# A change to a kernel

A Trainium2 kernel in Tile. Each change is traced through the code before it is run; then its result is given, and at the end why.

## The kernel

This version passes the check below. Parts that the changes do not touch are left out, as marked.

~~~python
from contextlib import ExitStack
from types import SimpleNamespace
import numpy as np
import concourse.bass as bass
import concourse.tile as tile
from concourse import mybir
from concourse._compat import with_exitstack
F32 = mybir.dt.float32
R = mybir.dt.float32r
I32 = mybir.dt.int32
U32 = mybir.dt.uint32
AF = mybir.ActivationFunctionType
ALU = mybir.AluOpType
AX = mybir.AxisListType
PSUM = bass.MemoryType.PSUM
DRAM = bass.MemoryType.DRAM
P = 128
B, L, D = 4, 1024, 128
T = B * L
W = 512
NT = T // W
TT = T // P
E, CAP = 8, 640
SLOTS = E * CAP
HID = 341
VW = 168
HCH = ((0, 128), (128, 128), (256, 85))
def _order_heads(w, perm):
    n = w.shape[0]
    return w.reshape(n, 16, 8)[:, :, list(perm)].reshape(n, 128)
def _pad_heads(w, one=0.0):
    n = w.shape[0]
    out = np.full((n, 16, 9), one, np.float32)
    out[:, :, :8] = w.reshape(n, 16, 8)
    return np.concatenate([out.reshape(n, 144), np.zeros((n, VW - 144), np.float32)], 1)
def _chunks(w):
    n = w.shape[0] // 128
    return w.reshape(n, 128, -1).transpose(1, 0, 2).reshape(128, -1)
def _constants():
    i = np.arange(128)
    f32 = np.float32
    cols = {
# ... lines 43 to 49 stand in the diff
        "down8": np.broadcast_to(8 - np.arange(8), (128, 8)),
        "base8": np.broadcast_to(CAP * np.arange(8), (128, 8)),
# ... lines 52 to 59 stand in the diff
        c = np.asarray(c, f32)
        const.append(c)
        at[name] = (n, c.shape[1])
        n += c.shape[1]
    pos = np.arange(L, dtype=f32)
    def angles(freq):
        return (pos[None, :] * freq[:, None].astype(f32)).astype(np.float64)
    a = angles((10000.0 ** (np.arange(0, 8, 2) / 8)).astype(f32))
    rot0 = np.stack(
        [np.tile(np.cos(a), (32, 1)), np.tile(np.concatenate([-np.sin(a), np.sin(a)]), (16, 1))], 1
    )
    half = np.arange(0, 64, 2, dtype=f32)
    inv = (f32(1.0) / (10000.0 ** (half / f32(64)).astype(np.float64)).astype(f32)).astype(f32)
    a = angles(inv)
# ... lines 74 to 82 stand in the diff
    )
    return np.concatenate(const, 1), at, rot0.astype(f32), rot1.astype(f32), rot2.astype(f32)
_EVEN, _ODD = [0, 2, 4, 6], [1, 3, 5, 7]
def _layout(i):
    f = {k: np.asarray(v) for k, v in i.items()}
    const, at, rot0, rot1, rot2 = _constants()
    out = {"const": const, "rot0": rot0, "rot1": rot1, "rot2": rot2}
    out["xT"] = f["L0_attn_x"].reshape(T, D).T
    vecs, where = [], {}
    def vec(name, v):
        v = np.asarray(v)
        where[name] = (sum(x.shape[1] for x in vecs), v.shape[1])
        vecs.append(v)
    col = lambda v: v.reshape(-1, 128).T
    w, bias = f["L0_attn_qkv_w"], f["L0_attn_qkv_b"]
    ab, ba = _EVEN + _ODD, _ODD + _EVEN
    out["l0_wqk"] = np.concatenate(
        [_order_heads(w[:, s : s + 128], p) for s in (0, 128) for p in (ab, ba)], 1
    )
    for n, x in enumerate("qk"):
        for y, p in (("a", ab), ("b", ba)):
            vec(f"l0_b{x}{y}", col(_order_heads(bias[128 * n : 128 * n + 128].reshape(1, 128), p)))
    out["l0_wv"] = _pad_heads(w[:, 256:])
    out["l0_bv"] = _pad_heads(bias[256:].reshape(1, 128), 1.0)
    out["l0_wo"] = f["L0_attn_out_w"]
    vec("l0_bo", col(f["L0_attn_out_b"]))
    out["l0_rw"] = f["L0_ffn_router_w"].T
    out["l0_sg"], out["l0_su"] = f["L0_ffn_sg"], f["L0_ffn_su"]
    out["l0_sd"] = _chunks(f["L0_ffn_sd"])
    out["l0_rg"], out["l0_ru"] = f["L0_ffn_rg"], f["L0_ffn_ru"]
    out["l0_rd"] = np.stack([_chunks(x) for x in f["L0_ffn_rd"]])
    vec("l1_g", col(f["L1_attn_ln_gamma"]))
    vec("l1_b", col(f["L1_attn_ln_beta"]))
    out["l1_wqk"] = np.concatenate([f["L1_attn_Wq"].T, f["L1_attn_Wk"].T], 1)
    vec("l1_bq", col(f["L1_attn_bq"]))
    vec("l1_bk", col(f["L1_attn_bk"]))
    out["l1_wv"] = _pad_heads(f["L1_attn_Wv"].T)
    out["l1_bv"] = _pad_heads(f["L1_attn_bv"].reshape(1, 128), 1.0)
# ... lines 121 to 135 stand in the diff
        b1[:, :HID] = f["L1_ffn_b1"][n].reshape(2, HID)
        vec(f"f1_b1{n}", col(b1))
        vec(f"f1_b2{n}", col(f["L1_ffn_b2"][n]))
    out["f1_wo"] = np.stack([_chunks(x) for x in f["L1_ffn_wo"]])
    out["f1_w1"] = f["L1_ffn_w1"]
    w2 = np.zeros((2, 384, 128), np.float32)
    w2[:, :HID] = f["L1_ffn_w2"]
    out["f1_w2"] = np.stack([_chunks(x) for x in w2])
    vec("l2_g", np.repeat(f["L2_attn_g"].reshape(1, 1), 128, 0))
    uv = f["L2_attn_uv_w"].T
    out["l2_uv"] = np.concatenate([uv, np.roll(uv[:, 512:], 64, 1)], 1)
    for name in ("gamma", "beta"):
        for n in range(2):
            v = f[f"L2_attn_{name}"][n]
            vec(f"l2_{name}{n}", col(v))
            vec(f"l2_{name}{n}t", col(np.roll(v, 64)))
    rel = f["L2_attn_w_rel"]
    out["l2_rel"] = np.concatenate([np.repeat(rel[-1:], 640), rel[::-1]]).reshape(1, -1)
    vec("l2_far", np.repeat(rel[-1:].reshape(1, 1), 128, 0))
    out["l2_ow"] = _chunks(f["L2_attn_o_w"].T)
    vec("l2_rs", col(f["L2_attn_res_scale"]))
    out["l2_rw"] = f["L2_ffn_router_w"].T
    out["l2_rg"], out["l2_ru"] = f["L2_ffn_wg"], f["L2_ffn_wu"]
    out["l2_rd"] = np.stack([_chunks(x) for x in f["L2_ffn_wd"]])
    out["l3_w"] = np.concatenate(
# ... lines 161 to 174 left out
def _bc(ap, axis, n):
    ap = ap.unsqueeze(axis)
    shape = list(ap.shape)
    shape[axis] = n
    return ap.to_broadcast(shape)
def _spread(k, rinv, n, w):
    nc = k.nc
    r = w.tile([P, 4, n, P // n], F32, name="spread_r")
    nc.gpsimd.tensor_copy(
        r.rearrange("p a n m -> p (a n) m"), _bc(rinv, 2, P // n)
    )
    ps = k.misc.tile([P, W], F32, name="misc")
    for i in range(4):
        nc.tensor.transpose(
            ps[:, i * P : (i + 1) * P], r[:, i].rearrange("p n m -> p (n m)"), k.ident
        )
    return ps
def _token_sums(k, sq, sel, n):
    nc = k.nc
    st = k.misc.tile([P, W], F32, name="misc")
    for i in range(4):
        nc.tensor.matmul(
            st[:, i * n : (i + 1) * n], sq[:, i * P : (i + 1) * P], sel, start=True, stop=True
        )
    return st[:, : 4 * n]
def _inv_std(k, sq, eps, w, sel=None, n=1):
    nc = k.nc
    st = _token_sums(k, sq, k.mean[:, 0:1] if sel is None else sel, n)
    r = w.tile([P, 4 * n], F32, name=f"inv{n}")
# ... lines 204 to 221 stand in the diff
    nc = k.nc
    s = w.tile([P, 4, P], F32, name="ln_s")
    nc.gpsimd.tensor_copy(s, _bc(r[:, 4 * t : 4 * t + 4], 2, P))
    ps = k.misc.tile([P, W], F32, name="misc")
    for i in range(4):
        nc.tensor.transpose(ps[:, i * P : (i + 1) * P], s[:, i], k.ident)
    return ps
def _layer_norm(k, second=None):
    nc, tc = k.nc, k.tc
    with tc.tile_pool(name="ln", bufs=3) as w, tc.tile_pool(
        name="ln_ps", bufs=5, space=PSUM
    ) as k.misc, tc.tile_pool(name="ln_st", bufs=1, space=PSUM) as sp:
        st = sp.tile([P, W], F32, name="ln_st")
        for t in range(NT):
            c = slice(t * W, (t + 1) * W)
            mean = k.misc.tile([P, W], F32, name="misc")
            nc.tensor.matmul(mean, k.mean, k.x[:, c], start=True, stop=True)
            nc.vector.tensor_tensor(k.xn[:, c], k.x[:, c], mean, ALU.subtract)
            sq = w.tile([P, W], F32, name="sq")
            nc.scalar.activation(sq, k.xn[:, c], AF.Square)
            for i in range(4):
                nc.tensor.matmul(
                    st[:, 4 * t + i : 4 * t + i + 1],
                    sq[:, i * P : (i + 1) * P],
# ... lines 246 to 250 left out
        nc.scalar.activation(k.inv, k.var, AF.Sqrt, bias=k.eps5)
        nc.vector.reciprocal(k.inv, k.inv)
        if second is not None:
            eps, gamma, beta, dst = second
# ... lines 255 to 274 left out
class _Steps:
    def __init__(self):
        self.queue = []
    def add(self, *gens):
        self.queue += gens
    def step(self):
        while self.queue:
            try:
                next(self.queue[0])
                return
            except StopIteration:
                self.queue.pop(0)
    def until(self, gen):
        while gen in self.queue:
# ... lines 289 to 292 left out
def _project_halves(k, wts, biases, rotary, xin, hl, ps, w, adder=None):
    nc = k.nc
    for part in range(2):
        for h in range(2):
            own = slice(h * W, (h + 1) * W)
# ... lines 298 to 311 left out
            hi, lo = w.tile([P, W], R, name="phi"), w.tile([P, W], R, name="plo")
# ... lines 313 to 321 left out
def _values(k, xin, wv, bv, v, ps):
    nc = k.nc
    for t in range(0, 8, 2):
        vp = ps()
# ... lines 326 to 331 left out
def _weigh(k, v, g, kc, pts, av, cols):
    for j in range(4):
        k.nc.tensor.matmul(
# ... lines 335 to 339 left out
            tile_position=(0, 32 * j),
# ... lines 341 to 359 left out
        o = w.tile([P, W], F32, name="oT")
# ... lines 361 to 364 left out
        nc.tensor.matmul(t, wo, o, start=True, stop=True)
# ... lines 366 to 368 left out
ENGINES = {mybir.EngineType.PE, mybir.EngineType.DVE, mybir.EngineType.Activation}
def _attention0(k, a):
# ... lines 371 to 373 left out
    with ExitStack() as s:
        pool = lambda name, bufs, **kw: s.enter_context(tc.tile_pool(name=name, bufs=bufs, **kw))
        wp = pool("w0", 1)
        wqk, wv, wo = k.load(wp, a["l0_wqk"]), k.load(wp, a["l0_wv"]), k.load(wp, a["l0_wo"])
        rot = k.load(wp, a["rot0"])
        bv = wp.tile([P, VW], F32, name="bv0")
        nc.sync.dma_start(bv, a["l0_bv"].to_broadcast([P, VW]))
        wts = [[wqk[:, (2 * m + n) * P : (2 * m + n + 1) * P] for n in range(2)] for m in range(2)]
# ... lines 382 to 389 left out
        vp, op, w, w1 = pool("v", 2), pool("o", 2), pool("aw", 2), pool("aw1", 1)
        pp = pool("p", 10)
        sp, mp = pool("s", 3, space=PSUM), pool("mx", 2, space=PSUM)
        avp = pool("av", 1, space=PSUM)
        two = lambda: mp.tile([P, 2, W], F32, name="mx")
# ... lines 395 to 399 left out
        def load(n):
            for part, dst in ((1, ks[n % NB]), (0, qs[n % NB])):
                src = _to_heads(k.hl[n // 4][part], n % 4)
                for i in range(2):
                    nc.sync.dma_start(
                        dst[64 * i : 64 * i + 32].bitcast(F32), src[i::2].rearrange("g r t -> r g t")
                    )
            for i in range(2):
                nc.sync.dma_start(
                    qs[n % NB][64 * i + 32 : 64 * i + 34].bitcast(F32),
                    k.zero[0:2].rearrange("p (g t) -> p g t", g=2),
                )
# ... lines 412 to 464 left out
        for _ in prepare(0):
# ... lines 466 to 469 left out
        for _ in _values(k, k.xn, wv, bv, v, two):
            pass
        s.enter_context(tc.manual_schedule(engines=ENGINES))
        most = maxima()
        for _ in range(32 + AHEAD):
            next(most)
        o = waiting = None
        for n in range(16):
# ... lines 478 to 492 left out
            for qh in range(2):
                av = None
                for kc in range(8):
                    pts = []
                    for half in range(2):
# ... lines 498 to 513 left out
                        if waiting is not None:
# ... lines 515 to 517 left out
                    def waiting(half, av=av, v=v, b=b, g=g, qh=qh, kc=kc, pts=pts, o=o):
# ... lines 519 to 537 left out
        for half in range(2):
            waiting(half)
        later.finish()
def _attention1(k, a):
    nc, tc = k.nc, k.tc
    LAG = 3
    with ExitStack() as s:
        pool = lambda name, bufs, **kw: s.enter_context(tc.tile_pool(name=name, bufs=bufs, **kw))
        wp = pool("w1", 1)
        wqk, wv, wo = k.load(wp, a["l1_wqk"]), k.load(wp, a["l1_wv"]), k.load(wp, a["l1_wo"])
# ... lines 548 to 551 left out
        wts = [[wqk[:, m * P : (m + 1) * P]] for m in range(2)]
        biases = [[k.vec("l1_b" + x)] for x in "qk"]
        xp, vp, op, w = pool("xl", 1), pool("v", 2), pool("o", 2), pool("aw", 2)
        hp, pp, ep = pool("heads", 2), pool("p", 18), pool("e", 4)
        big = pool("big", 3, space=PSUM)
        misc = pool("misc", 1, space=PSUM)
        avp = pool("av", 1, space=PSUM)
        two = lambda: big.tile([P, 2, W], F32, name="big")
        one = lambda: misc.tile([P, W], F32, name="misc")
        heads, values = {}, {}
# ... lines 562 to 568 left out
        def load(n):
            q, key = hp.tile([P, L], R, name="q32"), hp.tile([P, L], R, name="k32")
            for part, dst in ((1, key), (0, q)):
                src = _to_heads(k.hl[n // 4][part], n % 4)
                nc.sync.dma_start(dst.bitcast(F32), src.rearrange("h r t -> (h r) t"))
            heads[n] = q, key
        scale = 8.0**-0.5
        funcs = [(AF.Sigmoid, neg_mu), (AF.Exp, 0.0)]
        later = _Steps()
        for _ in prepare(0):
            pass
        load(0)
        s.enter_context(tc.manual_schedule(engines=ENGINES))
        o = None
        turn = 0
        waiting = []
        for n in range(16):
# ... lines 586 to 597 left out
            for qh in range(2):
                first = {}
                av = None
                for x in range(16):
                    kc = x % 8
                    for pair in range(2):
# ... lines 604 to 624 left out
                        if pair == 0 and waiting and (x < LAG or x >= 8 + LAG):
                            waiting.pop(0)()
# ... lines 627 to 646 left out
                    waiting.append(weigh)
        while waiting:
            waiting.pop(0)()
# ... lines 650 to 652 left out
    flat = lambda t: t.rearrange("p t e -> p (t e)")
    inside = k.misc.tile([P, W], F32, name="misc")
    nc.tensor.matmul(inside[:, : TT * E], k.before, flat(mask), start=True, stop=True)
    total = k.misc.tile([P, W], F32, name="misc")
# ... lines 657 to 673 left out
    part = pool.tile([P, E], F32, name="bis_part")
# ... lines 675 to 677 left out
        ps = k.misc.tile([P, W], F32, name="misc")
# ... lines 679 to 690 left out
    left = pool.tile([P, E], F32, name="bis_left")
# ... lines 692 to 700 left out
def _dispatch(k, rw, normed, by_weight, den_eps, keep, rows, buf):
    nc, tc = k.nc, k.tc
    got = []
    with tc.tile_pool(name="rt", bufs=1) as r, tc.tile_pool(name="rtw", bufs=2) as w, tc.tile_pool(
        name="rt_ps", bufs=4, space=PSUM
    ) as k.misc, tc.tile_pool(name="rt_lg", bufs=1, space=PSUM) as lp:
        xtok = rows.tile([P, TT, D], F32, name="xtok")
        for t in range(NT):
            ps = k.misc.tile([P, W], F32, name="misc")
# ... lines 710 to 735 left out
        down = _bc(k.down8, 1, TT)
# ... lines 737 to 771 left out
        for n in range(2):
# ... lines 773 to 780 left out
            back = keep.tile([P, TT], U32, name=f"back{n}")
# ... lines 782 to 797 left out
def _experts(k, wg, wu, wd, buf, res):
    nc, tc = k.nc, k.tc
    CH = CAP // P
    HALF = CAP // 2
    with tc.tile_pool(name="ew", bufs=2) as wp, tc.tile_pool(name="ex", bufs=2) as xp, tc.tile_pool(
        name="eps", bufs=1, space=PSUM
    ) as ps, tc.tile_pool(name="eps2", bufs=1, space=PSUM) as ps2:
        for e in range(E):
# ... lines 806 to 810 left out
            rows = xp.tile([P, CH, D], F32, name="rows")
            src = buf[e * CAP : (e + 1) * CAP, :].rearrange("(c p) d -> p c d", p=P)
            nc.sync.dma_start(rows, src)
            xT = xp.tile([P, CAP], F32, name="xT")
            tp = ps2.tile([P, 2, W], F32, name="rows_ps")
# ... lines 816 to 820 left out
            for f in range(4):
                cols = slice(f * P, (f + 1) * P)
                gp = ps.tile([P, 2, W], F32, name="gp")
                up = ps.tile([P, 2, W], F32, name="up")
                for n in range(2):
                    xs = xT[:, n * HALF : (n + 1) * HALF]
# ... lines 827 to 843 left out
            flat = out.rearrange("p c d -> p (c d)")
            nc.scalar.copy(flat[:, :W], op[:, 0, :])
            nc.scalar.copy(flat[:, W:], op[:, 1, :P])
            dst = res[e * CAP : (e + 1) * CAP, :].rearrange("(c p) d -> p c d", p=P)
            nc.sync.dma_start(dst, out)
def _collect(k, got, res, acc):
    nc, tc = k.nc, k.tc
    with tc.tile_pool(name="cl", bufs=6) as g, tc.tile_pool(name="cl_ps", bufs=2, space=PSUM) as ps:
        for t in range(NT):
            tp = ps.tile([P, W], F32, name="cl_tp")
# ... lines 854 to 873 left out
def _shared(k, a, acc):
    nc, tc = k.nc, k.tc
    with tc.tile_pool(name="sw", bufs=1) as wp, tc.tile_pool(name="sx", bufs=3) as xp, tc.tile_pool(
        name="s_ps", bufs=2, space=PSUM
    ) as ps, tc.tile_pool(name="so_ps", bufs=2, space=PSUM) as po:
        sg, su, sd = (k.load(wp, a["l0_" + n]) for n in ("sg", "su", "sd"))
        for t in range(NT):
            c = slice(t * W, (t + 1) * W)
            out = po.tile([P, W], F32, name="so")
            for f in range(8):
                cols = slice(f * P, (f + 1) * P)
                gp = ps.tile([P, W], F32, name="sgp")
                up = ps.tile([P, W], F32, name="sup")
                nc.tensor.matmul(gp, sg[:, cols], k.xn[:, c], start=True, stop=True)
                nc.tensor.matmul(up, su[:, cols], k.xn[:, c], start=True, stop=True)
                h = xp.tile([P, W], F32, name="sh")
                nc.scalar.activation(h, gp, AF.Silu)
                nc.vector.tensor_tensor(h, h, up, ALU.mult)
                nc.tensor.matmul(
                    out, sd[:, f * D : (f + 1) * D], h, start=f == 0, stop=f == 7
                )
            nc.vector.tensor_tensor(acc[:, c], acc[:, c], out, ALU.add)
            yield
def _together(*gens):
    for _ in range(NT):
        for g in gens:
            next(g)
    for g in reversed(gens):
        next(g, None)
def _layer0(k, a):
    _layer_norm(k)
    with k.tc.tile_pool(name="keep0", bufs=1) as keep:
        rw = k.load(keep, a["l0_rw"])
        with k.tc.tile_pool(name="rows0", bufs=1) as rows:
            got = _dispatch(k, rw, True, False, 0.0, keep, rows, k.buf[0])
# ... lines 909 to 1096 stand in the diff
    _local_layers(k, a)
def _gated(k, a):
    nc, tc = k.nc, k.tc
    S = 128.0
    with ExitStack() as s:
        pool = lambda name, bufs, **kw: s.enter_context(tc.tile_pool(name=name, bufs=bufs, **kw))
        wp = pool("gw", 1)
        uvw = k.load(wp, a["l2_uv"])
        ow = k.load(wp, a["l2_ow"])
        rot = wp.tile([P, 2, L], F32, name="rot2")
        nc.sync.dma_start(rot, a["rot2"])
        near = wp.tile([P, 2, W], F32, name="near")
        rel = a["l2_rel"]
        for j in range(2):
            band = bass.AP(rel.tensor, rel.offset + 256 - P * j, [[1, P], [1, W]])
            nc.sync.dma_start(near[:, j, :], band)
        far = wp.tile([P, 1], F32, name="far")
        nc.vector.tensor_scalar(far, k.vec("l2_far"), S**-0.5, None, ALU.mult)
        bp, kp, w = pool("gb", 2), pool("gk", 2), pool("gt", 2)
        k.big = pool("g_big", 2, space=PSUM)
        k.misc = pool("g_misc", 2, space=PSUM)
        accs = pool("g_acc", 1, space=PSUM)
        norm = wp.tile([P, TT], F32, name="gnorm")
        _unit_var(k, norm, w)
# ... lines 1121 to 1123 left out
        for b in range(B):
# ... lines 1125 to 1127 left out
            for half in range(2):
                own = slice(half * W, (half + 1) * W)
                src = k.xn[:, b * L + half * W : b * L + (half + 1) * W]
                rp = _spread_tile(k, norm, 2 * b + half, w)
# ... lines 1132 to 1135 left out
                    ps = k.big.tile([P, 2, W], F32, name="big")
# ... lines 1137 to 1147 left out
                ps = k.misc.tile([P, W], F32, name="misc")
# ... lines 1149 to 1157 left out
            qk = []
# ... lines 1159 to 1175 left out
            for half in range(2):
                own = slice(half * W, (half + 1) * W)
                kern = kp.tile([P, 8, W], F32, name="gkern")
                for jc in range(8):
                    ps = k.misc.tile([P, W], F32, name="misc")
# ... lines 1181 to 1191 left out
                acc = accs.tile([P, 2, W], F32, name="gacc")
# ... lines 1193 to 1203 left out
                ps = k.misc.tile([P, W], F32, name="misc")
# ... lines 1205 to 1214 left out
def _layer2(k, a):
    _layer_norm(k)
    with k.tc.tile_pool(name="keep2", bufs=1) as keep:
        rw = k.load(keep, a["l2_rw"])
        with k.tc.tile_pool(name="rows2", bufs=1) as rows:
# ... lines 1220 to 1234 left out
def _conv_heads(k, a, wl, q_d, k_d, v_d, b_d):
    nc, tc = k.nc, k.tc
    with tc.tile_pool(name="cv", bufs=2) as cp, tc.tile_pool(name="cvw", bufs=2) as w, tc.tile_pool(
        name="cv_ps", bufs=6, space=PSUM
    ) as k.misc:
        for b in range(B):
            for n, (name, dst) in enumerate((("q", q_d), ("k", k_d), ("v", v_d))):
                xp = cp.tile([P, L + 3], F32, name="cx")
                nc.vector.memset(xp[:, 0:3], 0.0)
                for half in range(2):
                    ps = k.misc.tile([P, W], F32, name="misc")
# ... lines 1246 to 1261 left out
                        sq = w.tile([P, W], F32, name="sq")
# ... lines 1263 to 1275 left out
                ps = k.misc.tile([P, W], F32, name="misc")
# ... lines 1277 to 1282 left out
def _delta_rule(k, q_d, k_d, v_d, b_d, o_d):
    nc, tc = k.nc, k.tc
    CH = 32
    N = L // CH
    HALF = slice(0, 64), slice(64, 128)
    with tc.tile_pool(name="di", bufs=1) as ip, tc.tile_pool(name="dw", bufs=2) as w:
        qc, kc = ip.tile([P, 8, L], F32, name="dq"), ip.tile([P, 8, L], F32, name="dk")
        vc, be = ip.tile([P, 4, L], F32, name="dv"), ip.tile([P, L], F32, name="dbe")
        oc = ip.tile([P, 4, L], F32, name="doc")
        heads = lambda t: t.rearrange("b (h d) t -> (b h) d t", d=8)
# ... lines 1293 to 1320 left out
        sm = ip.tile([P, CH - 1, 4, 8], F32, name="from_unit")
# ... lines 1322 to 1332 left out
        both = ip.tile([P, 2, CH - 1, 4, 8], F32, name="both")
# ... lines 1334 to 1363 left out
def _waves(k, a):
    nc, tc = k.nc, k.tc
    with tc.tile_pool(name="qw", bufs=1) as wp, tc.tile_pool(name="qx", bufs=2) as xp, tc.tile_pool(
        name="q_ps", bufs=3, space=PSUM
    ) as ps, tc.tile_pool(name="qo_ps", bufs=2, space=PSUM) as po:
        w1, w2 = k.load(wp, a["l3_w1"]), k.load(wp, a["l3_w2"])
# ... lines 1370 to 1409 left out
def _delta_out(k, wl, o_d, out):
    nc, tc = k.nc, k.tc
    with tc.tile_pool(name="do", bufs=3) as w, tc.tile_pool(name="do_ps", bufs=6, space=PSUM) as k.misc:
        sel = w.tile([P, 16], F32, name="sel_mean", bufs=1)
# ... lines 1414 to 1418 left out
            sq = w.tile([P, W], F32, name="sq")
# ... lines 1420 to 1422 left out
            ps = k.misc.tile([P, W], F32, name="misc")
# ... lines 1424 to 1427 left out
def _layer3(k, a, out):
    _layer_norm(k)
    with k.tc.tile_pool(name="w3", bufs=1) as wp:
# ... lines 1431 to 1436 left out
def kernel_body(ctx: ExitStack, tc: tile.TileContext, a, out, at, where):
    nc = tc.nc
    k = SimpleNamespace(nc=nc, tc=tc)
    one = ctx.enter_context(tc.tile_pool(name="one", bufs=1))
    dram = ctx.enter_context(tc.tile_pool(name="dram", bufs=1, space=DRAM))
    def load(pool, ap, name=None):
        t = pool.tile(list(ap.shape), F32, name=name or ap.tensor.name + "_sb")
        nc.sync.dma_start(t, ap)
        return t
    k.load = load
# ... lines 1447 to 1450 left out
    k.xn = one.tile([P, T], F32, name="xn")
# ... lines 1452 to 1456 left out
    k.vec = lambda name: vecs[:, where[name][0] : sum(where[name])]
    k.ones = one.tile([P, P], F32, name="ones")
    nc.vector.memset(k.ones, 1.0)
    k.mean = one.tile([P, P], F32, name="mean")
# ... lines 1461 to 1467 left out
    k.var, k.inv = one.tile([P, TT], F32, name="var"), one.tile([P, TT], F32, name="inv")
# ... lines 1469 to 1473 left out
    k.rows = [dram.tile([B, P, L], F32, name="rows_" + n) for n in "qkv"]
    k.rows += [dram.tile([B, 16, L], F32, name="rows_b"), dram.tile([B, P, L], F32, name="rows_o")]
    with tc.tile_pool(name="zero", bufs=1) as zp:
# ... lines 1477 to 1491 left out
    laid, at, where = _layout(inputs)
# ... lines 1493 to 1501 left out
~~~

## The check

Each version is built for the chip and then run in the instruction-level simulator with its race detector on. The run must end, and the outputs must be finite and agree with the reference within bounds. A version can fail by a data race, a semaphore race, a deadlock, NaN or inf, wrong values, a read of memory that it has not written, or a refusal by the build. The simulator fills memory that was never written with NaN and refuses most reads of bytes that still belong to an earlier tile. Tile gives a tile its slot at its first write; tiles of one tag take their slots in the order in which the code first writes them, while other ready work may be reordered; a deadlock over slots is found when the kernel is built.

## Change 1, to the kernel above

~~~diff
--- before.py
+++ after.py
@@ -43,7 +43,6 @@
         "ident": np.eye(128),
         "before": i[:, None] < i[None, :],
         "exch": i[:, None] + i[None, :] == 127,
-        "sel2": i[:, None] // 64 == np.arange(2),
         "odd": i[:, None] // 16 % 2,
         "sel16": i[:, None] // 8 == np.arange(16),
         "unit": np.repeat(np.eye(8).reshape(2, 32), 64, 0),
@@ -52,8 +51,10 @@
         "dump0": SLOTS + 2 * (i[:, None] + 128 * np.arange(TT)),
         "dump1": SLOTS + 2 * (i[:, None] + 128 * np.arange(TT)) + 1,
     }
-    back = 128 + i[:, None] - np.arange(256)[None, :]
+    back = 64 + i[:, None] % 64 - i[None, :]
     cols["band"] = np.where((back >= 0) & (back <= 64), 0.0, -1e30)
+    first = (i[:, None] < 64) & (i[None, :] < 64)
+    cols["band0"] = np.where(first, -1e30, cols["band"])
     const, at = [], {}
     n = 0
     for name, c in cols.items():
@@ -74,9 +75,10 @@
     base = ((half + f32(0.4 * 64)) / f32(1.4 * 64)).astype(np.float64)
     power = ((pos - L // 2) / f32(32)).astype(np.float64)
     scale = (base[:, None] ** power[None, :]).astype(f32).astype(np.float64)
-    c, s = np.tile(np.cos(a), (4, 1)), np.tile(np.concatenate([-np.sin(a), np.sin(a)]), (2, 1))
-    scale = np.tile(scale, (4, 1))
-    rot1 = np.stack([c * scale, s * scale, c / scale, s / scale], 1)
+    c, s = np.tile(np.cos(a), (2, 1)), np.concatenate([-np.sin(a), np.sin(a)])
+    scale = np.tile(scale, (2, 1))
+    rot1 = np.stack([8 * c * scale, 8 * s * scale, c / scale, s / scale])
+    rot1 = rot1.reshape(2, 2, 64, 8, 128).transpose(4, 3, 0, 1, 2)
     a = angles((10000.0 ** (np.arange(64) / 64)).astype(f32))
     rot2 = np.stack(
         [np.tile(np.cos(a), (2, 1)), np.concatenate([-np.sin(a), np.sin(a)])], 1
@@ -121,15 +123,10 @@
     out["l1_wo"] = f["L1_attn_Wo"].T
     vec("l1_bo", col(f["L1_attn_bo"]))
     vec("l1_mu", np.repeat(f["L1_attn_mu"].reshape(1, 1), 128, 0))
-    wqkv = f["L1_ffn_wqkv"]
-    turn = (np.arange(1024).reshape(16, 2, 32)[:, ::-1]).reshape(1024)
-    out["f1_wqkv"] = np.concatenate([wqkv, wqkv[:, :, turn]], 2)
+    out["f1_wqkv"] = f["L1_ffn_wqkv"]
+    q, k = f["L1_ffn_q_scale"], f["L1_ffn_k_scale"]
+    out["f1_s"] = np.concatenate([q, np.roll(q, 32, 1), k, np.roll(k, 32, 1)], 1)
     for n in range(2):
-        q, k = f["L1_ffn_q_scale"][n], f["L1_ffn_k_scale"][n]
-        vec(f"f1_qs{n}", col(np.tile(q, 2)))
-        vec(f"f1_qt{n}", col(np.tile(np.roll(q, 32), 2)))
-        vec(f"f1_ks{n}", col(np.tile(k, 2)))
-        vec(f"f1_kt{n}", col(np.tile(np.roll(k, 32), 2)))
         vec(f"f1_g{n}", col(f["L1_ffn_ln_g"][n]))
         vec(f"f1_b{n}", col(f["L1_ffn_ln_b"][n]))
         b1 = np.zeros((2, 384), np.float32)
@@ -204,18 +201,6 @@
     nc.scalar.activation(r, st, AF.Sqrt, bias=eps)
     nc.vector.reciprocal(r, r)
     return _spread(k, r, n, w)
-def _norm_tile(k, src, dst, eps, w, gamma=None, beta=None):
-    nc = k.nc
-    mean = k.misc.tile([P, W], F32, name="misc")
-    nc.tensor.matmul(mean, k.mean, src, start=True, stop=True)
-    cen = w.tile([P, W], F32, name="cen")
-    nc.vector.tensor_tensor(cen, src, mean, ALU.subtract)
-    sq = w.tile([P, W], F32, name="sq")
-    nc.scalar.activation(sq, cen, AF.Square)
-    r = _inv_std(k, sq, eps, w)
-    nc.vector.tensor_tensor(dst, cen, r, ALU.mult)
-    if gamma is not None:
-        nc.vector.tensor_scalar(dst, dst, gamma, beta, ALU.mult, ALU.add)
 def _flat(t):
     return t.rearrange("p t d -> p (t d)")
 def _spread_tile(k, r, t, w):
@@ -909,188 +894,338 @@
             _attention0(k, a)
         _experts(k, a["l0_rg"], a["l0_ru"], a["l0_rd"], k.buf[0], k.res[0])
         _together(_shared(k, a, k.x), _collect(k, got, k.res[0], k.x))
+class _Slots:
+    def __init__(self):
+        self.now, self.due = 0, {}
+    def after(self, n, fn):
+        self.due.setdefault(self.now + n, []).append(fn)
+    def step(self, fn=None):
+        for f in self.due.pop(self.now, []):
+            f()
+        if fn is not None:
+            fn()
+        self.now += 1
+    def run(self, *lists):
+        order = [((i + 0.5) / len(x), n, i) for n, x in enumerate(lists) for i in range(len(x))]
+        for _, n, i in sorted(order):
+            self.step(lists[n][i])
+def _local_chunk(k, e, n, b, half, prev):
+    nc, line = k.nc, e.line
+    z = SimpleNamespace()
+    wqkv, wo, w1, w2 = e.wts[n]
+    c0 = half * W
+    src = e.y[b] if n else k.xn[:, b * L : (b + 1) * L]
+    def shift(dst, cur, last):
+        nc.sync.dma_start(dst[:64], cur[:64])
+        nc.sync.dma_start(dst[64:, 1:], cur[64:, : W - 1])
+        if half:
+            nc.sync.dma_start(dst[64:, 0:1], last[64:])
+        else:
+            nc.gpsimd.memset(dst[64:, 0:1], 0.0)
+    def begin():
+        z.h = e.hp.tile([P, W], F32, name="lh")
+        shift(z.h, src[:, c0 : c0 + W], src[:, c0 - 1 : c0] if half else None)
+        z.qk = [e.qkp.tile([P, 2 * W], F32, name="lqk") for _ in range(4)]
+        z.n2 = e.sp.tile([P, 4, 16], F32, name="ln2")
+        z.va = e.vp.tile([P, 4, 8, 65], F32, name="lva")
+        nc.gpsimd.memset(z.va[:, :, :, 64:65], 1.0)
+    def project(t, part):
+        ps = e.ps()
+        own = slice(part * W, (part + 1) * W)
+        nc.tensor.matmul(ps, z.h[:, t * P : (t + 1) * P], wqkv[:, own], start=True, stop=True)
+        heads = ps.rearrange("p (h d) -> p h d", d=64)
+        if part == 2:
+            line.after(1, lambda: nc.scalar.copy(z.va[:, t, :, :64], heads))
+            return
+        sq = e.tp.tile([P, W], F32, name="lt")
+        r = [e.tp.tile([P, W], F32, name="lt") for _ in range(2)]
+        def turn():
+            nc.scalar.activation(sq, ps, AF.Square)
+            tab = e.tab[n][:, 4 * half + t, part]
+            nc.vector.tensor_tensor(
+                r[0].rearrange("p (h d) -> p h d", d=64), heads, _bc(tab[:, 0], 1, 8), ALU.mult
+            )
+            y = r[1].rearrange("p (h x d) -> p h x d", x=2, d=32)
+            xs = ps.rearrange("p (h x d) -> p h x d", x=2, d=32)
+            for x in range(2):
+                sel = tab[:, 1, 32 * x : 32 * x + 32]
+                nc.vector.tensor_tensor(y[:, :, x], xs[:, :, 1 - x], _bc(sel, 1, 8), ALU.mult)
+        def add():
+            nc.vector.tensor_reduce(
+                z.n2[:, t, 8 * part : 8 * part + 8],
+                sq.rearrange("p (h d) -> p h d", d=64),
+                AX.X,
+                ALU.add,
+            )
+            nc.gpsimd.tensor_tensor(z.qk[t][:, own], r[0], r[1], ALU.add)
+        line.after(1, turn)
+        line.after(2, add)
+    def front(t, part):
+        def fn():
+            if (t, part) == (0, 0):
+                begin()
+            project(t, part)
+        return fn
+    z.front = [front(t, part) for t in range(4) for part in range(3)]
+    def roots():
+        nc.scalar.activation(z.n2, z.n2, AF.Sqrt)
+        nc.vector.tensor_scalar(z.n2, z.n2, 1e-12, None, ALU.max)
+        nc.vector.reciprocal(z.n2, z.n2)
+        z.qT = e.qp.tile([P, 4, W], F32, name="lqT")
+        z.kT = e.qp.tile([P, 4, 64 + W], F32, name="lkT")
+        z.vs = e.vp.tile([P, 4, 8, 65], F32, name="lvs")
+        if half:
+            nc.sync.dma_start(z.kT[:, :, :64], prev.kT[:, :, W:])
+            nc.sync.dma_start(z.vs[:64, 0], prev.va[64:, 3])
+        else:
+            nc.gpsimd.memset(z.kT[:, :, :64], 0.0)
+            nc.gpsimd.memset(z.vs[:64, 0], 0.0)
+        nc.sync.dma_start(z.vs[:64, 1:], z.va[64:, :3])
+        nc.sync.dma_start(z.vs[64:], z.va[:64])
+        unit(0)
+    def unit(t):
+        for part, eng in ((0, nc.vector), (1, nc.gpsimd)):
+            y = z.qk[t][:, part * W : (part + 1) * W].rearrange("p (h d) -> p h d", d=64)
+            eng.tensor_tensor(y, y, _bc(z.n2[:, t, 8 * part : 8 * part + 8], 2, 64), ALU.mult)
+    def turned(t, part):
+        def fn():
+            if part == 0 and t < 3:
+                unit(t + 1)
+            ps = e.ps()
+            for c in range(4):
+                at = part * W + c * P
+                nc.tensor.transpose(ps[:, c * P : (c + 1) * P], z.qk[t][:, at : at + P], k.ident)
+            dst = z.kT[:, :, 64 + t * P : 64 + (t + 1) * P] if part else z.qT[:, :, t * P : (t + 1) * P]
+            line.after(1, lambda: nc.scalar.copy(dst, ps.rearrange("p (c t) -> p c t", c=4)))
+        return fn
+    z.roots = roots
+    z.turned = [turned(t, part) for t in range(4) for part in range(2)]
+    units = [SimpleNamespace(t=t, g=g) for t in range(4) for g in range(2)]
+    o = {}
+    def scores(u):
+        def fn():
+            ps = e.ps()
+            for hp in range(2):
+                for i in range(2):
+                    at = slice((2 * hp + i) * P, (2 * hp + i + 1) * P)
+                    rows = slice(64 * i, 64 * i + 64)
+                    for x in range(2):
+                        c = u.t * P + 64 * x
+                        nc.tensor.matmul(
+                            ps[64 * x : 64 * x + 64, at],
+                            z.qT[rows, 2 * u.g + hp, c : c + 64],
+                            z.kT[rows, 2 * u.g + hp, c : c + P],
+                            start=True,
+                            stop=True,
+                            tile_position=(64 * i, 64 * x),
+                        )
+            u.s = e.smp.tile([P, 4, P], F32, name="lsm")
+            mx = e.sp.tile([P, 4], F32, name="lmx")
+            def less():
+                band = k.band0 if half == 0 and u.t == 0 else k.band
+                s = ps.rearrange("p (h j) -> p h j", h=4)
+                nc.vector.tensor_tensor(u.s, s, _bc(band, 1, 4), ALU.add)
+                nc.vector.tensor_reduce(mx, u.s, AX.X, ALU.max)
+                nc.vector.tensor_tensor(u.s, u.s, _bc(mx, 2, P), ALU.subtract)
+            line.after(1, less)
+            line.after(2, lambda: nc.scalar.activation(u.s, u.s, AF.Exp))
+        return fn
+    def weights(u):
+        def fn():
+            ps = e.ps()
+            for h in range(4):
+                nc.tensor.transpose(ps[:, h * P : (h + 1) * P], u.s[:, h], k.ident)
+            u.p = e.pp.tile([P, W], F32, name="lpT")
+            line.after(1, lambda: nc.scalar.copy(u.p, ps))
+        return fn
+    def values(u):
+        def fn():
+            ps = e.ps()
+            for h in range(4):
+                for x in range(2):
+                    nc.tensor.matmul(
+                        ps[64 * x : 64 * x + 64, 65 * h : 65 * h + 65],
+                        u.p[:, h * P + 64 * x : h * P + 64 * x + 64],
+                        (z.va if x else z.vs)[:, u.t, 4 * u.g + h],
+                        start=True,
+                        stop=True,
+                        tile_position=(0, 64 * x),
+                    )
+            if u.g == 0:
+                o[u.t] = e.op.tile([P, 8, 64], F32, name="lo")
+            r = e.sp.tile([P, 4], F32, name="lrs")
+            def divide():
+                s = ps[:, :260].rearrange("p (h d) -> p h d", d=65)
+                nc.vector.reciprocal(r, s[:, :, 64])
+                nc.vector.tensor_tensor(
+                    o[u.t][:, 4 * u.g : 4 * u.g + 4], s[:, :, :64], _bc(r, 2, 64), ALU.mult
+                )
+            line.after(1, divide)
+        return fn
+    def gather(t):
+        def fn():
+            if t == 0:
+                z.oT = e.otp.tile([P, 4, W], F32, name="loT")
+            ps = e.ps()
+            y = o[t].rearrange("p h d -> p (h d)")
+            for c in range(4):
+                nc.tensor.transpose(ps[:, c * P : (c + 1) * P], y[:, c * P : (c + 1) * P], k.ident)
+            dst = z.oT[:, :, t * P : (t + 1) * P]
+            line.after(1, lambda: nc.scalar.copy(dst, ps.rearrange("p (c t) -> p c t", c=4)))
+        return fn
+    z.soft = []
+    for i in range(len(units) + 4):
+        if i < 8:
+            z.soft.append(scores(units[i]))
+        if 0 <= i - 1 < 8:
+            z.soft.append(weights(units[i - 1]))
+        if 0 <= i - 2 < 8:
+            z.soft.append(values(units[i - 2]))
+        if i >= 4 and i % 2 == 0:
+            z.soft.append(gather((i - 4) // 2))
+    def down():
+        ps = e.ps()
+        for c in range(4):
+            nc.tensor.matmul(
+                ps, wo[:, c * D : (c + 1) * D], z.oT[:, c], start=c == 0, stop=c == 3
+            )
+        z.x1 = e.xp.tile([P, W], F32, name="lx1")
+        z.h1 = e.hp.tile([P, W], F32, name="lh1")
+        def add():
+            nc.vector.tensor_tensor(z.x1, src[:, c0 : c0 + W], ps, ALU.add)
+            shift(z.h1, z.x1, prev.x1[:, W - 1 :] if half else None)
+        line.after(1, add)
+    def centre():
+        ps = e.ps()
+        nc.tensor.matmul(ps, k.mean, z.h1, start=True, stop=True)
+        z.sq = e.tp.tile([P, W], F32, name="lt")
+        line.after(1, lambda: nc.vector.tensor_tensor(z.h1, z.h1, ps, ALU.subtract))
+        line.after(2, lambda: nc.scalar.activation(z.sq, z.h1, AF.Square))
+    def spread():
+        ps = e.ps()
+        for i in range(4):
+            nc.tensor.matmul(
+                ps[:, i : i + 1], z.sq[:, i * P : (i + 1) * P], k.mean[:, 0:1], start=True, stop=True
+            )
+        z.var = e.sp.tile([P, 4], F32, name="lvar")
+        line.after(1, lambda: nc.vector.tensor_copy(z.var, ps[:, :4]))
+    z.out1 = [down, None, None, None, centre, None, None, spread]
+    def stds():
+        nc.scalar.activation(z.var, z.var, AF.Sqrt, bias=k.eps5)
+        nc.vector.reciprocal(z.var, z.var)
+        z.s = e.tp.tile([P, 4, P], F32, name="lt")
+        nc.gpsimd.tensor_copy(z.s, _bc(z.var, 2, P))
+    def norm():
+        ps = e.ps()
+        for i in range(4):
+            nc.tensor.transpose(ps[:, i * P : (i + 1) * P], z.s[:, i], k.ident)
+        g = k.vec(f"f1_g{n}")
+        line.after(
+            1, lambda: nc.vector.scalar_tensor_tensor(z.h1, z.h1, g, ps, ALU.mult, ALU.mult)
+        )
+        z.hid = []
+    def up(c):
+        c0, m = HCH[c]
+        def fn():
+            ps = [e.ps() for _ in range(2)]
+            for part in range(2):
+                at = part * HID + c0
+                nc.tensor.matmul(ps[part][:m], w1[:, at : at + m], z.h1, start=True, stop=True)
+            ge = e.tp.tile([P, W], F32, name="lt")
+            z.hid.append(ge)
+            b1 = e.b1[n][:m]
+            def gate():
+                nc.scalar.activation(ge[:m], ps[1][:m], AF.Gelu, bias=b1[:, 3 + c : 4 + c])
+            def times():
+                nc.vector.scalar_tensor_tensor(
+                    ge[:m], ps[0][:m], b1[:, c : c + 1], ge[:m], ALU.add, ALU.mult
+                )
+            line.after(1, gate)
+            line.after(2, times)
+        return fn
+    def last():
+        ps = e.ps()
+        for c, (_, m) in enumerate(HCH):
+            nc.tensor.matmul(
+                ps, w2[:m, c * D : (c + 1) * D], z.hid[c][:m], start=c == 0, stop=c == 2
+            )
+        def add():
+            b2 = k.vec(f"f1_b2{n}")
+            if n == 0:
+                nc.vector.scalar_tensor_tensor(
+                    e.y[b][:, c0 : c0 + W], ps, b2, z.x1, ALU.add, ALU.add
+                )
+                return
+            y = e.tp.tile([P, W], F32, name="lt")
+            nc.vector.scalar_tensor_tensor(y, ps, b2, z.x1, ALU.add, ALU.add)
+            acc = k.x[:, b * L + c0 : b * L + c0 + W]
+            nc.gpsimd.tensor_tensor(acc, acc, y, ALU.add)
+        line.after(1, add)
+    z.stds = stds
+    z.out2 = [norm, None, up(0), up(1), up(2), None, None, last]
+    return z
 def _local_layers(k, a):
     nc, tc = k.nc, k.tc
     with ExitStack() as s:
         pool = lambda name, bufs, **kw: s.enter_context(tc.tile_pool(name=name, bufs=bufs, **kw))
+        e = SimpleNamespace(line=_Slots())
         wp = pool("fw", 1)
-        rot = wp.tile([P, 4, L], F32, name="rot1")
-        nc.sync.dma_start(rot, a["rot1"])
-        wts = []
+        names = ("f1_wqkv", "f1_wo", "f1_w1", "f1_w2")
+        e.wts = [[k.load(wp, a[x][n], f"{x}{n}") for x in names] for n in range(2)]
+        e.hp, e.qkp, e.sp, e.vp = pool("lh", 2), pool("lqk", 6), pool("ls", 3), pool("lv", 2)
+        e.tp, e.qp, e.smp, e.pp = pool("lt", 10), pool("lqT", 2), pool("lsm", 3), pool("lpT", 2)
+        e.op, e.otp, e.xp = pool("lo", 2), pool("loT", 2), pool("lx1", 3)
+        psp = pool("lps", 8, space=PSUM)
+        e.ps = lambda: psp.tile([P, W], F32, name="lps")
+        e.y = [wp.tile([P, L], F32, name=f"ly{b}") for b in range(B)]
+        e.tab, e.b1 = [], []
         for n in range(2):
-            wts.append(
-                [
-                    k.load(wp, a[name][n], f"{name}{n}")
-                    for name in ("f1_wqkv", "f1_wo", "f1_w1", "f1_w2")
-                ]
-            )
-        xp, hp, ap, w = pool("fx", 2), pool("fh", 2), pool("fa", 1), pool("fw3", 2)
-        pw = pool("fp", 3)
-        k.big = pool("f_big", 2, space=PSUM)
-        k.misc = pool("f_misc", 2, space=PSUM)
-        tps = pool("f_tp", 1, space=PSUM)
-        ops = pool("f_o", 1, space=PSUM)
-        for b in range(B):
-            x = k.xn[:, b * L : (b + 1) * L]
-            for n in range(2):
-                out = xp.tile([P, L], F32, name="fx2")
-                _local_layer(k, n, wts[n], rot, x, out, xp, hp, ap, w, pw, tps, ops)
-                x = out
-            c = slice(b * L, (b + 1) * L)
-            nc.gpsimd.tensor_tensor(k.x[:, c], k.x[:, c], x, ALU.add)
-def _shift(k, x, hp):
-    h = hp.tile([P, L], F32, name="shifted")
-    k.nc.gpsimd.tensor_copy(h[:64, :], x[:64, :])
-    k.nc.vector.memset(h[64:, 0:1], 0.0)
-    k.nc.vector.tensor_copy(h[64:, 1:], x[64:, : L - 1])
-    return h
-def _local_layer(k, n, wts, rot, x, out, xp, hp, ap, w, pw, tps, ops):
-    nc = k.nc
-    wqkv, wo, w1, w2 = wts
-    h = _shift(k, x, hp)
-    v = ap.tile([P, 8, W], F32, name="lv")
-    for t in range(8):
-        ps = k.misc.tile([P, W], F32, name="misc")
-        nc.tensor.matmul(
-            ps, h[:, t * P : (t + 1) * P], wqkv[:, 1024:1536], start=True, stop=True
-        )
-        nc.scalar.copy(v[:, t, :], ps)
-    qT, kT = ap.tile([P, 4, L], F32, name="lq"), ap.tile([P, 4, L], F32, name="lk")
-    qn = ap.tile([P, 8, 8], F32, name="lqn")
-    for c in range(4):
-        for half in range(2):
-            own = slice(half * W, (half + 1) * W)
-            for part, dst in ((0, qT), (1, kT)):
-                ps = k.big.tile([P, 2, W], F32, name="big")
-                for m in range(2):
-                    at = m * 1536 + part * W + c * P
+            tab = wp.tile([P, 8, 2, 2, 64], F32, name=f"ltab{n}")
+            nc.sync.dma_start(tab, a["rot1"])
+            scale = wp.tile([P, 4 * 64], F32, name=f"lscale{n}")
+            nc.sync.dma_start(scale, a["f1_s"][n : n + 1].to_broadcast([P, 4 * 64]))
+            flat = tab.rearrange("p t a x d -> p t (a x d)")
+            nc.vector.tensor_tensor(flat, flat, _bc(scale, 1, 8), ALU.mult)
+            e.tab.append(tab)
+            b1 = wp.tile([P, 6], F32, name=f"lb1{n}")
+            ps = e.ps()
+            for part in range(2):
+                for c, (at, m) in enumerate(HCH):
+                    x = 3 * part + c
+                    at += part * HID
                     nc.tensor.matmul(
-                        ps[:, m, :], wqkv[:, at : at + P], h[:, own], start=True, stop=True
-                    )
-                sq = w.tile([P, W], F32, name="sq")
-                nc.scalar.activation(sq, ps[:, 0, :], AF.Square)
-                st = _token_sums(k, sq, k.sel2, 2)
-                t = [w.tile([P, W], F32, name=f"lrot{m}") for m in range(2)]
-                for m in range(2):
-                    scale = k.vec(f"f1_{'qk'[part]}{'st'[m]}{n}")
-                    nc.vector.scalar_tensor_tensor(
-                        t[m], ps[:, m, :], scale, rot[:, 2 * part + m, own], ALU.mult, ALU.mult
-                    )
-                if part == 0:
-                    nc.scalar.activation(
-                        qn[:, 4 * half : 4 * half + 4, 2 * c : 2 * c + 2],
-                        st.rearrange("p (i j) -> p i j", j=2),
-                        AF.Sqrt,
-                    )
-                    nc.gpsimd.tensor_tensor(dst[:, c, own], t[0], t[1], ALU.add)
-                else:
-                    nc.gpsimd.tensor_tensor(t[0], t[0], t[1], ALU.add)
-                    r = w.tile([P, 8], F32, name="lkn")
-                    nc.scalar.activation(r, st, AF.Sqrt)
-                    nc.vector.tensor_scalar(r, r, 1e-12, None, ALU.max)
-                    nc.vector.reciprocal(r, r)
-                    rp = _spread(k, r, 2, w)
-                    nc.vector.tensor_tensor(dst[:, c, own], t[0], rp, ALU.mult)
-    nc.vector.tensor_scalar(qn, qn, 1e-12, None, ALU.max)
-    nc.vector.reciprocal(qn, qn)
-    nc.vector.tensor_scalar(qn, qn, 8.0, None, ALU.mult)
-    o = ap.tile([P, 4, L], F32, name="lo")
-    for ph in range(2):
-        for hp2 in range(4):
-            acc = ops.tile([P, W], F32, name="lacc")
-            for pp in range(4):
-                p = 4 * ph + pp
-                k0 = 0 if p else P
-                keys = slice((p - 1) * P + k0, (p + 1) * P)
-                ps = k.big.tile([P, 2, W], F32, name="big")
-                for i in range(2):
-                    rows = slice(64 * i, 64 * i + 64)
-                    nc.tensor.matmul(
-                        ps[:, i, k0:256],
-                        qT[rows, hp2, p * P : (p + 1) * P],
-                        kT[rows, hp2, keys],
+                        ps[:m, x : x + 1],
+                        e.wts[n][2][:, at : at + m],
+                        k.vec(f"f1_b{n}"),
                         start=True,
                         stop=True,
-                        tile_position=(64 * i, 0),
                     )
-                sm = pw.tile([P, 2, 256], F32, name="lsm")
-                nc.vector.tensor_tensor(
-                    sm[:, :, k0:], ps[:, :, k0:256], _bc(k.band[:, k0:], 1, 2), ALU.add
-                )
-                mx = pw.tile([P, 2], F32, name="lmx")
-                rs = pw.tile([P, 2], F32, name="lrs")
-                nc.vector.tensor_reduce(mx, sm[:, :, k0:], AX.X, ALU.max)
-                scale = qn[:, p, 2 * hp2 : 2 * hp2 + 2]
-                nc.vector.scalar_tensor_tensor(mx, mx, -1.0, scale, ALU.mult, ALU.mult)
-                for i in range(2):
-                    nc.scalar.activation(
-                        sm[:, i, k0:],
-                        sm[:, i, k0:],
-                        AF.Exp,
-                        bias=mx[:, i : i + 1],
-                        scale=scale[:, i : i + 1],
-                        accum_out=rs[:, i : i + 1],
+                    nc.vector.tensor_tensor(
+                        b1[:m, x : x + 1], ps[:m, x : x + 1], k.vec(f"f1_b1{n}")[:m, x : x + 1], ALU.add
                     )
-                nc.vector.reciprocal(rs, rs)
-                for i in range(2):
-                    nc.vector.tensor_scalar(
-                        sm[:, i, k0:], sm[:, i, k0:], rs[:, i : i + 1], None, ALU.mult
-                    )
-                tp = tps.tile([P, 2, 2, P], F32, name="ltp")
-                pT = pw.tile([P, 2, 2, P], F32, name="lpT")
-                kcs = (0, 1) if p else (1,)
-                for i in range(2):
-                    for kc in kcs:
-                        nc.tensor.transpose(
-                            tp[:, i, kc, :], sm[:, i, kc * P : (kc + 1) * P], k.ident
-                        )
-                nc.scalar.copy(pT[:, :, kcs[0] :, :], tp[:, :, kcs[0] :, :])
-                for i in range(2):
-                    for kc in kcs:
-                        nc.tensor.matmul(
-                            acc[64 * i : 64 * i + 64, pp * P : (pp + 1) * P],
-                            v[:, p - 1 + kc, (2 * hp2 + i) * 64 : (2 * hp2 + i + 1) * 64],
-                            pT[:, i, kc, :],
-                            start=kc == kcs[0],
-                            stop=kc == 1,
-                            tile_position=(0, 64 * i),
-                        )
-            nc.vector.tensor_copy(o[:, hp2, ph * W : (ph + 1) * W], acc)
-    x1 = xp.tile([P, L], F32, name="fx1", bufs=1)
-    for half in range(2):
-        own = slice(half * W, (half + 1) * W)
-        ps = k.misc.tile([P, W], F32, name="misc")
-        for c in range(4):
-            nc.tensor.matmul(
-                ps, wo[:, c * D : (c + 1) * D], o[:, c, own], start=c == 0, stop=c == 3
-            )
-        nc.vector.tensor_tensor(x1[:, own], x[:, own], ps, ALU.add)
-    h = _shift(k, x1, hp)
-    b1 = k.vec(f"f1_b1{n}")
-    for half in range(2):
-        own = slice(half * W, (half + 1) * W)
-        _norm_tile(
-            k, h[:, own], h[:, own], k.eps5, w, k.vec(f"f1_g{n}"), k.vec(f"f1_b{n}")
-        )
-        down = ops.tile([P, W], F32, name="lacc")
-        for c, (c0, m) in enumerate(HCH):
-            ps = k.big.tile([P, 2, W], F32, name="big")
-            for part in range(2):
-                at = part * HID + c0
-                nc.tensor.matmul(
-                    ps[:m, part, :], w1[:, at : at + m], h[:, own], start=True, stop=True
-                )
-            ge = w.tile([P, W], F32, name="lge")
-            nc.scalar.activation(ge[:m], ps[:m, 1, :], AF.Gelu, bias=b1[:m, 3 + c : 4 + c])
-            nc.vector.scalar_tensor_tensor(
-                ge[:m], ps[:m, 0, :], b1[:m, c : c + 1], ge[:m], ALU.add, ALU.mult
-            )
-            nc.tensor.matmul(
-                down, w2[:m, c * D : (c + 1) * D], ge[:m], start=c == 0, stop=c == 2
-            )
-        nc.vector.scalar_tensor_tensor(
-            out[:, own], down, k.vec(f"f1_b2{n}"), x1[:, own], ALU.add, ALU.add
-        )
+            e.b1.append(b1)
+        s.enter_context(tc.manual_schedule(engines=ENGINES))
+        chunks, prev = [], None
+        for n in range(2):
+            for b in range(B):
+                for half in range(2):
+                    prev = _local_chunk(k, e, n, b, half, prev)
+                    chunks.append(prev)
+        none = SimpleNamespace(front=[], turned=[], soft=[], out1=[], out2=[])
+        none.roots = none.stds = lambda: None
+        at = lambda i: chunks[i] if 0 <= i < len(chunks) else none
+        line = e.line
+        for i in range(-1, len(chunks) + 1):
+            before, own, after = (at(i + d) for d in (-1, 0, 1))
+            line.run(own.soft, after.front, before.out1)
+            line.step()
+            line.step()
+            after.roots()
+            before.stds()
+            line.step()
+            line.run(after.turned, before.out2)
+        while line.due:
+            line.step()
 def _layer1(k, a):
     _layer_norm(k, (k.eps6, k.vec("l1_g"), k.vec("l1_b"), k.xl))
     _attention1(k, a)
~~~

### Trace

1. The hunks, in order.
- `_constants`: `sel2` goes; `band` becomes [128,128]; `band0` is added.
- `rot1`: new shape (128,8,2,2,64), token on partitions, factor 8 on q.
- `_layout`: `f1_wqkv` loses its turned copy; `f1_s` [2,256] replaces four vecs.
- `_norm_tile` is removed.
- `_Slots`, `_local_chunk` and a new `_local_layers`: one PSUM tag `lps` (8 bufs), SBUF tags `lh`, `lh1`, `lqk`, `lt`, `lva`, `lvs`, `lqT`, `lkT`, `lsm`, `lpT`, `lo`, `loT`, `lx1`, `ly*`, `ltab*`, under `manual_schedule`.

2. New name `k.band0`. The lines that bind `k.band`, `k.ident` and the other constants (1452 to 1456) are left out and the diff does not touch them. Whether `band0` is bound, or `sel2` is still looked up, cannot be read.

3. SBUF, bytes per partition. Weights per layer: wqkv 6144, wo 2048, w1 682×4=2728, w2 1536, so about 25 KiB for two. `ly` 16 KiB, `ltab` 16, `lscale` 2. Pools: `lh`+`lh1` 8 KiB, `lqk` 24, `lva`+`lvs` 4×8320=32.5, `lt` 20, `lqT` 16, `lkT` 2×9216=18, `lsm` 6, `lpT` 4, `lo` 4, `loT` 16, `lx1` 6. The sum is about 213 KiB if every tag takes `bufs` slots. Recount: 25+16+16+2=59; pools 8+24+32.5+20+16+18+6+4+4+16+6=154.5; total 213.5 KiB.

4. Does 213.5 KiB fit? The Trainium skill, "SBUF — State Buffer", gives 224 KiB active per partition and about 208 KiB once the descriptor scratch is reserved. The pool `one` lives for the whole kernel: `k.xn = one.tile([P, T], F32)` is 16384 B. `k.x[:, c]` spans T columns too, another 16384 B, though its allocation is among the lines left out.

5. The sum in bytes, since it decides the build.
- `fw`: 2×(6144+2048+2728+1536)=24912. The 1536 columns of wqkv follow from the old `at = m * 1536`; wo has 4 chunks of D; w1 has `2*HID`; w2 has 3 chunks. `ly` 4×4096=16384. `ltab` 8×2×2×64×4=8192, two names, 16384. `lscale` 2×1024=2048. `lb1` 48. Total 59776.
- `lh` pool: tags `lh`, `lh1`, 2×2×2048=8192.
- `lqk`: 6×4096=24576.
- `ls`: 3×(256+16+16+16)=912 before padding.
- `lv`: 4×8×65×4=8320, tags `lva`, `lvs`, two each, 33280.
- `lt`: 10×2048=20480.
- `lqT` pool: `lqT` 2×8192=16384, `lkT` 4×576×4=9216, 18432.
- `lsm` 3×2048=6144; `lpT` 4096; `lo` 4096; `loT` 2×8192=16384; `lx1` 6144.
Pools: 8192+24576+912+33280+20480+16384+18432+6144+4096+4096+16384+6144=159120. With `fw`: 218896 B.

6. All of these pools are entered on the one ExitStack `s` and stay open to the end of `_local_layers`. Against about 208 KiB the new pools alone exceed by about 6,000 B. With the printed tiles of `one` (`xn` 16384, `ones` 512, `mean` 512, `var` and `inv` 256) the total is 236560 B, above even the physical 224 KiB = 229376 B. `k.x`, the constants and `vecs` add more. Is any tag counted twice? Default tags go by name; `lh`/`lh1`, `lva`/`lvs` and `lqT`/`lkT` carry different names, so each owns `bufs` slots. Can a tag live in fewer slots? `prev.kT`, `prev.va` and `prev.x1` are read while the next chunk's tiles are written, so those tags hold two at once, and all four `ly` are written before layer 1 reads `ly0`. By the printed shapes the pools do not fit, if the allocator reserves every slot.

7. Comparison with the removed code: `rot1` 16384, weights 2×(10240+6312)=33104, `fx` 12288, `fh` 8192, `fa` about 65800, `fw3` about 30000, `fp` about 12400: roughly 178 KiB, plus `xn` and `x` 32 KiB, 210 KiB. This passed, which disagrees with 208 KiB as the limit; resolved with 224 KiB as the upper bound, which 210 respects. The new total with `xn` and `x` is 218896+32768=251664 B, over by 22288 B at least. The finding holds under either limit.

8. `scores`, PSUM. One tile `ps` of [P,W] fp32, one bank. For `hp=0`: `i=0,x=0` writes partitions 0-63, columns 0-127, from row tile 0; `i=0,x=1` partitions 64-127; `i=1,x=0` partitions 0-63, columns 128-255, `tile_position=(64, 0)`. Row tiles 0 and 64 thus write the same bank and the same quadrants. The Trainium skill, "PSUM — Partial Sum Buffer", states that different row tiles cannot use one bank at the same time and that such writes raise a collision or give wrong sums. The old code used `ps[:, i, ...]` of a [P,2,W] tile, one bank per row tile. No other engine's instruction stands between these matmuls, and Tile gives two TensorE instructions queue order only. This is a bank conflict, met at the first `scores(units[0])` if the kernel builds.

9. Order in `_Slots`. In `z.soft`, trip i=1 lists `scores(1)`, `weights(0)`. For chunk 0 (i=0): soft has 28 entries, front 12, out1 empty. Keys: soft0 0.018, front0 0.042, soft1 0.054, soft2 0.089. `scores(0)` runs at step s, Exp is due s+2, `weights(0)` runs at s+3: ordered. `scores(1)` is soft1 (0.054), then soft3 `scores(2)`, soft4 `weights(1)`: three steps later, ordered. Due functions fire before `fn`, so `values` one step after `weights` sees `u.p` copied.

10. `roots` and `stds` follow two empty steps, which flush the +2 `add` writing `n2` and the +1 copy into `z.var`. `down` of `before` (key 0.06) reads `z.oT`, gathered a round earlier. `e.y[b]` of layer 0 is written long before chunk 8 begins.

11. Indices. `kT` column j holds token c0−64+j; queries at c see columns c..c+127, so `back = 64 + i%64 − j` matches. `vs` holds tokens shifted by 64 for x=0. For x=1 keys are tokens tP..tP+127, which is `va[:, t]`. `band0` masks the zeroed first 64 keys, and the diagonal stays open, so the row sum is at least 1. Gamma enters in `norm`; beta folds through `w1` into `b1`, read only on `[:m]`, the rows written.

12. Operand legality: `shift` and the `vs` moves are SBUF to SBUF DMAs; GpSimd touches only SBUF; each VectorE op has at most one PSUM input. Removed blocks carried only Tile-made waits.

13. Ranking. The space sum of steps 5 to 7 is met at build, on every schedule, before any instruction runs. The row-tile conflict of step 8 would come next, in the simulator, and decides the outcome only if the allocator packs tighter than `bufs` per tag. The forecast is a refusal by the build for lack of SBUF.

Verdict before the run: the build refuses it (chance of passing: 7 in 100).

### Result

The version was refused by the build.

~~~text
ValueError: Not enough space for pool "lqT" with 34 kb per partition, max_allocated=0 in MemoryType.SB. There was 26.71875 kb per partition left
  Pool allocated at kernel.py:1170
  line 1634, in kernel: kernel_body(tc, a, out, at, where)
~~~

## Trying a fix

Step 5 found it: its `lqT` 16384 plus `lkT` 18432 make the message's 34 kb. The pools behind it take 36864 B more, so 71680 B meet 27360 left: a repair must free 44320 B; this try takes them from tiles whose extra slots or storage program order never needs.

~~~diff
--- before.py
+++ after.py
@@ -972,7 +972,7 @@
         nc.vector.tensor_scalar(z.n2, z.n2, 1e-12, None, ALU.max)
         nc.vector.reciprocal(z.n2, z.n2)
-        z.qT = e.qp.tile([P, 4, W], F32, name="lqT")
+        z.qT = e.qp.tile([P, 4, W], F32, name="lqT", bufs=1)
         z.kT = e.qp.tile([P, 4, 64 + W], F32, name="lkT")
-        z.vs = e.vp.tile([P, 4, 8, 65], F32, name="lvs")
+        z.vs = e.vp.tile([P, 4, 8, 65], F32, name="lvs", bufs=1)
         if half:
             nc.sync.dma_start(z.kT[:, :, :64], prev.kT[:, :, W:])
@@ -1173,10 +1173,10 @@
         names = ("f1_wqkv", "f1_wo", "f1_w1", "f1_w2")
         e.wts = [[k.load(wp, a[x][n], f"{x}{n}") for x in names] for n in range(2)]
-        e.hp, e.qkp, e.sp, e.vp = pool("lh", 2), pool("lqk", 6), pool("ls", 3), pool("lv", 2)
+        e.hp, e.qkp, e.sp, e.vp = pool("lh", 2), pool("lqk", 4), pool("ls", 3), pool("lv", 2)
         e.tp, e.qp, e.smp, e.pp = pool("lt", 10), pool("lqT", 2), pool("lsm", 3), pool("lpT", 2)
-        e.op, e.otp, e.xp = pool("lo", 2), pool("loT", 2), pool("lx1", 3)
+        e.op, e.otp, e.xp = pool("lo", 2), pool("loT", 1), pool("lx1", 3)
         psp = pool("lps", 8, space=PSUM)
         e.ps = lambda: psp.tile([P, W], F32, name="lps")
-        e.y = [wp.tile([P, L], F32, name=f"ly{b}") for b in range(B)]
+        e.y = [k.xn[:, b * L : (b + 1) * L] for b in range(B)]
         e.tab, e.b1 = [], []
         for n in range(2):
~~~

Freed: `ly` 16384, `lqk` 8192, `lqT` 8192, `lvs` 8320, `loT` 8192, together 49280 B, leaving 4960. Each single slot's last reader is emitted before the next chunk's first write, and `k.xn` columns are overwritten only after the next half's `begin` has read them, so no slot deadlock is expected. Open risks: the row-tile sharing of step 8, the unseen binding of `band0`, and whatever else the build refusal hid. Chance of passing: 66 in 100.

The patched version failed with a data race.

~~~text
PsumBankConflict: PSUM bank conflict (core 0): PE WRITE(lps_19303) and the earlier PE WRITE(lps_19303) both use PSUM bank 4, partitions 0-31, and nothing orders them: the earlier instruction is PE instruction #8227 and engine PE is only synchronized with PE instructions through #8202. PSUM collision: two Tensor Engine matmuls from different row tiles (stationary operands at SBUF partitions 0 and 64, tiling mode 64x64) write the same PSUM bank quadrant (partitions 0-63 and 0-63) without ordering. The PE array runs different row tiles of one tiling mode concurrently; on trn2 this is NRT error 1004 (PSUM_COLLISION) at 4 or more fp32 columns per matmul and silently wrong sums at 1-2 columns. Order the two with a semaphore wait, or put them on different banks. (neuron-cc's scheduler fences such pairs, in a pass concourse does not run; Tile serializes the accesses to each PSUM bank.)
[cut]
~~~

### A second try, on top of the first

The first try's cause held: the build now ends, and the fault of step 8 that the refusal hid shows. The message names two writes of one `lps` tile, bank 4, stationary operands at partitions 0 and 64, tiling mode 64x64. In `scores` the stationary `z.qT[rows, ...]` starts at `64 * i`, while all four `at` slices lie in one 512-column `ps`. So `i=0` and `i=1` write the same bank and quadrants with only queue order between them. The change set this off by folding the old `ps[:, i, ...]`, one bank per row tile, into one. A repair needs a bank per `i`; a wait between the pairs would serialize them. In `values` both positions are `(0, 64 * x)`, one row tile, so it needs nothing.

~~~diff
--- before.py
+++ after.py
@@ -1005,13 +1005,13 @@
     def scores(u):
         def fn():
-            ps = e.ps()
+            ps = [e.ps() for _ in range(2)]
             for hp in range(2):
                 for i in range(2):
-                    at = slice((2 * hp + i) * P, (2 * hp + i + 1) * P)
+                    at = slice(hp * P, (hp + 1) * P)
                     rows = slice(64 * i, 64 * i + 64)
                     for x in range(2):
                         c = u.t * P + 64 * x
                         nc.tensor.matmul(
-                            ps[64 * x : 64 * x + 64, at],
+                            ps[i][64 * x : 64 * x + 64, at],
                             z.qT[rows, 2 * u.g + hp, c : c + 64],
                             z.kT[rows, 2 * u.g + hp, c : c + P],
@@ -1024,6 +1024,8 @@
             def less():
                 band = k.band0 if half == 0 and u.t == 0 else k.band
-                s = ps.rearrange("p (h j) -> p h j", h=4)
-                nc.vector.tensor_tensor(u.s, s, _bc(band, 1, 4), ALU.add)
+                y = u.s.rearrange("p (h i) j -> p h i j", i=2)
+                for i in range(2):
+                    s = ps[i][:, : 2 * P].rearrange("p (h j) -> p h j", h=2)
+                    nc.vector.tensor_tensor(y[:, :, i], s, _bc(band, 1, 2), ALU.add)
                 nc.vector.tensor_reduce(mx, u.s, AX.X, ALU.max)
                 nc.vector.tensor_tensor(u.s, u.s, _bc(mx, 2, P), ALU.subtract)
~~~

Each `i` now writes its own bank, so the two row tiles no longer meet in one. `less` puts head `2 * hp + i` where `weights` expects it, through a strided view of `u.s`. The eight `lps` slots still cover the extra tile, since every score tile is read one step after its writes; SBUF totals stay as they are. What remains open is the numeric agreement, which no run has reached yet. Chance of passing: 82 in 100.

The patched version passed the check.

The run confirms both repairs for the check, with values in bounds; the patched version was not run on a chip. It cures the faults. Given up are the second slots of `lqT`, `lvs` and `loT`, two of `lqk`, and the separate `ly` tiles, so `k.xn` is overwritten; no run tested these hunks one by one. "A repair needs a bank per `i`" is too strong: the second message also allows a semaphore wait.

## Why change 1 failed

A pool takes bytes × `bufs` for each tag it holds, and it is refused when that exceeds what is left, as the first message states. Pools that are open together, as on one ExitStack, add up. Before the change they came to 172768 B by the printed shapes, and fitted.

The second fault has its own rule, from step 8's page: matmuls from different row tiles of one tiling mode must not write the same bank quadrant without a wait or an explicit drain between them. Before, each `i` had its own bank.

On a chip. The build refuses this version, so no program exists and nothing reaches a chip.

The trace in hindsight. The byte sum of steps 5 and 6 decided the build; 218896 B recounts, and the first message bears out `bufs` slots per tag. Step 8's finding was right too, and it came second, as step 13 ranked it; once the space was mended, it decided the next run without any tighter packing by the allocator.

Step 6's "all four `ly` are written before layer 1 reads `ly0`" is false: chunk 8's `begin` reads `ly0` in round i=7, before chunk 6's `last` first writes `ly3`. All four are still live together, since `down` of chunks 8 and 9 reads `ly0` later. The patched version needs none of them, because layer 0's output can overwrite `k.xn`. Step 10's "`e.y[b]` of layer 0 is written long before chunk 8 begins" holds for `ly0`, which chunk 8 reads, but is false for `ly3`, for the same reason.

Step 7 rested on the left-out `k.x`, and "resolved with 224 KiB" was a guess; the message and the unpadded sum give 27360+147216=174576 B for these pools. Its "`fw3` about 30000" and "roughly 178 KiB" are false: `fw3` is 2×12336=24672 B and the removed pools total 172768 B, 205536 B with `xn` and `x`, so the passing kernel does not disagree with 208 KiB.

Step 9's "soft3 `scores(2)`, soft4 `weights(1)`: three steps later" miscounts: `front1` at 0.125 intervenes, which makes four. In its "`values` one step after `weights`", the two are at least three soft entries apart.

Step 2's doubt on `k.band0` closes: the patched version uses it and passes.

To carry over. When a change keeps several SBUF pools open together, as on one ExitStack, add bytes × `bufs` for every distinct tile name in each pool, plus the kernel-long pools, and compare with the usable space per partition before tracing the schedule. Then check that matmuls from different row tiles of one tiling mode do not write the same PSUM bank quadrant without a wait or an explicit drain between them, since a build refusal can hide that fault.
